# A change to a kernel

A Trainium2 kernel in raw Bass. Each change is traced through the code before it is run; then its result is given, and at the end why.

## The inputs

From the reference program:

~~~python
kernel_name = 'mk_flamingo_gated_d1_seqx_r8_04e664'
~~~

The reference program's inputs, by name, type and shape:

~~~text
x: float32 [32, 64, 512]
ctx_1024: float32 [32, 64, 128]
g_xattn: float32 [1]
g_ffn: float32 [1]
L0_xattn_Wq: float32 [64, 64]
L0_xattn_Wk: float32 [64, 64]
L0_xattn_Wv: float32 [64, 64]
L0_xattn_Wskip: float32 [64, 64]
L0_ffn_A: float32 [64, 16, 512]
L0_ffn_B: float32 [64, 512, 16]
L0_ffn_Wr: float32 [64, 512]
~~~

## The kernel

This version passes the check below. Parts that the changes do not touch are left out, as marked.

~~~python
from contextlib import ExitStack
import concourse.bass as bass
from concourse import mybir
F32 = mybir.dt.float32
F32R = mybir.dt.float32r
ALU = mybir.AluOpType
ACT = mybir.ActivationFunctionType
AX_X = mybir.AxisListType.X
P = 128
EPS = 1e-5
REPLACED = -3.0e38
FFN_SCALING = 32.0 / 16
class Tile:
    def __init__(self, number, rounds=None):
        self.number, self.rounds = number, rounds
    def __add__(self, k):
        return Tile(self.number + k, self.rounds)
    @property
    def parity(self):
        return self.number % 2
    def count(self, per_tile, more=0):
        fixed = per_tile * self.number + more
        return fixed if self.rounds is None else self.rounds * (2 * per_tile) + fixed
    def dma_count(self, more=0):
        fixed = 16 * (self.number // 2 + more)
        return fixed if self.rounds is None else self.rounds * 16 + fixed
def after(engine, semaphore, value):
    if not isinstance(value, int) or value > 0:
        engine.wait_ge(semaphore, value)
def after_apart(engine, semaphore, value):
    after(engine, semaphore, value)
    engine.nop(nofuse=True)
def flamingo_block(nc, x, ctx, g_xattn, g_ffn, Wq, Wk, Wv, Wskip, A, B, Wr, out):
    batches, C, N = x.shape
    M = ctx.shape[2]
    K, RANK, D = A.shape
    TILES = batches * C // P
    NCH = N // P
    DCH = D // P
    KR = K * RANK
    KCH = KR // P
    RPC = P // K
    TOP = 8
    H_BLOCKS = [(0, 6), (6, 12), (12, 17)]
    FIRST_FULL, LAST_FULL = 4, TILES - 3
    ROUNDS = (LAST_FULL - FIRST_FULL + 1) // 2
    x_t = x.rearrange("(t b) c n -> t (b c) n", b=2)
    out_t = out.rearrange("(t b) c n -> t (b c) n", b=2)
    ctx_t = ctx.rearrange("(t b) c m -> t (b c) m", b=2)
    A_v = A.rearrange("k (j r) d -> r k j d", r=RPC)
    B_v = B.rearrange("k d r -> k (d r)")
    with ExitStack() as stack:
        def sb(name, shape, dt=F32):
            return stack.enter_context(nc.sbuf_tensor(name, shape, dt))
        def bank(name):
            return stack.enter_context(nc.psum_tensor(name, [P, 512], F32))
        def sem(name):
            return stack.enter_context(nc.semaphore(name))
# ... lines 59 to 67 left out
        tanh_g = sb("tanh_g", [P, 2])
        qk_bd = sb("qk_bd", [P, P])
        wv_bd = sb("wv_bd", [P, P])
# ... lines 71 to 73 left out
        a_hi = sb("a_hi", [P, DCH, K + KR], F32R)
        a_lo = sb("a_lo", [P, DCH, K + KR], F32R)
# ... lines 76 to 79 left out
        ct = [sb(f"ct{u}", [P, M]) for u in range(2)]
        xn = sb("xn", [P, N])
        xn_hi = [sb(f"xn_hi{u}", [P, N], F32R) for u in range(2)]
        xn_lo = [sb(f"xn_lo{u}", [P, N], F32R) for u in range(2)]
        g_hi = [sb(f"g_hi{u}", [P, 2, M], F32R) for u in range(2)]
        g_lo = [sb(f"g_lo{u}", [P, 2, M], F32R) for u in range(2)]
        v_hi = [sb(f"v_hi{u}", [P, 2 * P], F32R) for u in range(2)]
        v_lo = [sb(f"v_lo{u}", [P, 2 * P], F32R) for u in range(2)]
# ... lines 88 to 97 left out
        x1 = [sb(f"x1_{u}", [P, N]) for u in range(2)]
        stats2 = sb("stats2", [P, 6])
        mean_var2 = sb("mean_var2", [P, 2])
        rstd2 = sb("rstd2", [P, 2])
        xf = sb("xf", [P, N])
# ... lines 103 to 118 left out
        ps_e = [bank("ps_e0"), bank("ps_e1")]
        ps_pt = bank("ps_pt")
        ps_yx = bank("ps_yx")
        ps_h = [bank("ps_h0"), bank("ps_h1"), bank("ps_h2")]
        ps_out = bank("ps_out")
        ps_gv = ps_h[2]
        qk_in = sem("qk_in")
        g_in = sem("g_in")
        vs_in = sem("vs_in")
        wr_in = sem("wr_in")
# ... lines 129 to 135 left out
        zeroed = sem("zeroed")
        qk_t = sem("qk_t")
        vs_t = sem("vs_t")
        wr_t = sem("wr_t")
        a_t = sem("a_t")
        qkv_ready = sem("qkv_ready")
        ws_ready = sem("ws_ready")
        wr_hi_made = sem("wr_hi_made")
        wr_lo_made = sem("wr_lo_made")
        a_hi_made = sem("a_hi_made")
        a_lo_made = sem("a_lo_made")
        b_hi_made = sem("b_hi_made")
        b_lo_made = sem("b_lo_made")
        gv_made = sem("gv_made")
        e_made = sem("e_made")
        pt_made = sem("pt_made")
        y_made = sem("y_made")
        xft_made = sem("xft_made")
        h_made = sem("h_made")
        hgt_made = sem("hgt_made")
        out_made = sem("out_made")
        gv_hi_made = sem("gv_hi_made")
        xn_hi_made = sem("xn_hi_made")
        exp_made = sem("exp_made")
        pt_hi_made = sem("pt_hi_made")
        xft_hi_made = sem("xft_hi_made")
        gate_exp_made = sem("gate_exp_made")
        hgt_hi_made = sem("hgt_hi_made")
        ln1_step = sem("ln1_step")
        xn_made = sem("xn_made")
        gv_lo_made = sem("gv_lo_made")
        max_made = sem("max_made")
        rec_made = sem("rec_made")
        pt_lo_made = sem("pt_lo_made")
        x1_made = sem("x1_made")
        ln2_step = sem("ln2_step")
        xf_made = sem("xf_made")
# ... lines 173 to 178 left out
        xn_lo_made = sem("xn_lo_made")
        norm_made = sem("norm_made")
        rstd2_step = sem("rstd2_step")
        def steps(engine, step):
            for i in range(FIRST_FULL):
                step(Tile(i), 0 <= i + 1 < TILES, 0 <= i < TILES, 0 <= i - 1 < TILES, 0 <= i - 2 < TILES)
            with engine.Fori(0, ROUNDS) as rounds:
                for u in range(2):
                    step(Tile(FIRST_FULL + u, rounds), True, True, True, True)
            for i in range(LAST_FULL + 1, TILES + 2):
                step(Tile(i), 0 <= i + 1 < TILES, 0 <= i < TILES, 0 <= i - 1 < TILES, 0 <= i - 2 < TILES)
        def is_step(i, number):
            return i.rounds is None and i.number == number
        a_banks = [ps_h[1], ps_out, ps_h[0]]
        A_GROUPS = 2 * DCH
        b_view = b_raw[:].rearrange("p c (d j r) -> p c j d r", j=KCH, r=RPC)
        def a_group(g):
            return g % DCH, g // DCH
        block = stack.enter_context(nc.Block())
        @block.sync
        def _(sp):
            def load_b(c):
                for r in range(RPC):
                    width = P * RANK - r
                    sp.dma_start(b_raw[r * K:(r + 1) * K, c, 0:width],
                                 B_v[:, c * P * RANK + r:c * P * RANK + r + width]).then_inc(b_in[c], 16)
            sp.dma_start(xt[0][:], x_t[0]).then_inc(x_in[0], 16)
            sp.dma_start(wq[:], Wq).then_inc(qk_in, 16)
            sp.dma_start(wk2[:], Wk.unsqueeze(1).to_broadcast([C, 2, C])).then_inc(qk_in, 16)
            sp.dma_start(wv2[:], Wv.unsqueeze(1).to_broadcast([C, 2, C])).then_inc(vs_in, 16)
            sp.dma_start(ct[0][:], ctx_t[0]).then_inc(ctx_in[0], 16)
            sp.dma_start(ws2[:], Wskip.unsqueeze(1).to_broadcast([C, 2, C])).then_inc(vs_in, 16)
            sp.dma_start(wr[:], Wr).then_inc(wr_in, 16)
            sp.dma_start(xt[1][:], x_t[1]).then_inc(x_in[1], 16)
            sp.dma_start(ct[1][:], ctx_t[1]).then_inc(ctx_in[1], 16)
            for r in range(RPC):
                sp.dma_start(a_raw[r * K:(r + 1) * K, :, :], A_v[r]).then_inc(a_in, 16)
            load_b(0)
            load_b(1)
            def step(i, prep, attend, middle, last):
                if attend and (i.rounds is not None or i.number + 2 < TILES):
                    after(sp, gv_made, i.count(1, 1))
                    t2 = (i + 2).count(1)
                    sp.dma_start(ct[i.parity][:], ctx_t[t2]).then_inc(ctx_in[i.parity], 16)
                if last:
                    after(sp, result_made, (i + -2).count(1, 1))
                    sp.dma_start(out_t[(i + -2).count(1)], result[i.parity][:]).then_inc(stored[i.parity], 16)
                if attend and (i.rounds is not None or i.number + 2 < TILES):
                    after(sp, x1_made, i.count(1, 1))
                    sp.dma_start(xt[i.parity][:], x_t[t2]).then_inc(x_in[i.parity], 16)
                if is_step(i, 0):
                    load_b(2)
                    load_b(3)
            steps(sp, step)
            for u in range(2):
                sp.wait_ge(stored[u], 16 * (TILES // 2))
        @block.gpsimd
        def _(pool):
            nc.gpsimd.memset(ident[:], 0.0).then_inc(const_made, 1)
            nc.gpsimd.memset(minus_half[:], -0.5).then_inc(const_made, 1)
            pool.wait_ge(const_made, 1)
            nc.gpsimd.affine_select(out=ident[:], in_=ident[:], compare_op=ALU.not_equal, fill=1.0, base=0,
                                    pattern=[[-1, P]], channel_multiplier=1).then_inc(const_made, 1)
            def split_b(c):
                pool.wait_ge(b_hi_made, c + 1)
                nc.gpsimd.tensor_tensor(b_lo[:, :, c * P:(c + 1) * P], b_view[:, c, :, :, 0],
                                        b_hi[:, :, c * P:(c + 1) * P].bitcast(F32), ALU.subtract).then_inc(b_lo_made, 1)
            def prepare(p):
                after_apart(pool, ln1_step, p.count(2, 2))
                nc.gpsimd.tensor_scalar(rstd1[:, 1:2], mean_var1[:, 1:2], EPS, None, ALU.add).then_inc(rstd1_step, 1)
                after(pool, rstd1_step, p.count(2, 1))
                nc.gpsimd.tensor_tensor(rstd1[:, 0:1], rstd1[:, 1:2], minus_half[:], ALU.pow).then_inc(rstd1_step, 1)
                after(pool, xn_hi_made, p.count(1, 1))
                nc.gpsimd.tensor_tensor(xn_lo[p.parity][:], xn[:], xn_hi[p.parity][:].bitcast(F32), ALU.subtract).then_inc(xn_lo_made, 1)
            prepare(Tile(0))
            def step(i, prep, attend, middle, last):
                if attend:
                    for s in range(2):
                        after(pool, rec_made, i.count(2, s + 1))
                        nc.gpsimd.tensor_tensor(prob_n[:, s], prob[:, s],
                                                prob_rec[:, s, :].unsqueeze(2).to_broadcast([P, 4, M]), ALU.mult).then_inc(norm_made, 1)
                if prep:
                    prepare(i + 1)
                if is_step(i, 1):
                    split_b(2)
                if attend:
                    after_apart(pool, ln2_step, i.count(2, 2))
                    nc.gpsimd.tensor_scalar(rstd2[:, 1:2], mean_var2[:, 1:2], EPS, None, ALU.add).then_inc(rstd2_step, 1)
                    after(pool, rstd2_step, i.count(2, 1))
                    nc.gpsimd.tensor_tensor(rstd2[:, 0:1], rstd2[:, 1:2], minus_half[:], ALU.pow).then_inc(rstd2_step, 1)
                if is_step(i, 0):
                    split_b(0)
                    split_b(1)
                if is_step(i, 1):
                    split_b(3)
            steps(pool, step)
        @block.scalar
        def _(act):
            for n, g in enumerate((g_xattn, g_ffn)):
                act.dma_start(gates_in[:, n:n + 1], g.rearrange("(a n) -> a n", a=1).to_broadcast([P, 1])).then_inc(g_in, 16)
            act.wait_ge(g_in, 32)
            nc.scalar.activation(tanh_g[:], gates_in[:], ACT.Tanh).then_inc(tanh_made, 1)
            def split_a(groups):
                for g in groups:
                    c, half = a_group(g)
                    col = K + half * 512
                    act.wait_ge(a_t, g + 1)
                    nc.scalar.activation(a_hi[:, c, col:col + 512], a_banks[g % 3][:], ACT.Copy).then_inc(a_hi_made, 1)
            def split_b(c):
                act.wait_ge(b_in[c], 16 * RPC)
                nc.scalar.activation(b_hi[:, :, c * P:(c + 1) * P], b_view[:, c, :, :, 0], ACT.Copy).then_inc(b_hi_made, 1)
            def split_xn(p):
                after(act, xn_made, p.count(1, 1))
                nc.scalar.activation(xn_hi[p.parity][:], xn[:], ACT.Copy).then_inc(xn_hi_made, 1)
            def split_gv(p):
                u = p.parity
                after(act, gv_made, p.count(1, 1))
                for b in range(2):
                    nc.scalar.activation(g_hi[u][b * C:(b + 1) * C, b, :], ps_gv[b * C:(b + 1) * C, 0:M], ACT.Copy)
                nc.scalar.activation(v_hi[u][:, 0:C], ps_gv[:, P:P + C], ACT.Copy)
                nc.scalar.activation(v_hi[u][:, P + C:2 * P], ps_gv[:, P + C:2 * P], ACT.Copy).then_inc(gv_hi_made, 1)
            split_xn(Tile(0))
            act.wait_ge(zeroed, 8)
            split_gv(Tile(0))
            act.wait_ge(wr_t, 1)
            nc.scalar.activation(a_hi[:, :, 0:K], ps_pt[:, 0:DCH * K].rearrange("p (c k) -> p c k", c=DCH), ACT.Copy).then_inc(wr_hi_made, 1)
            def step(i, prep, attend, middle, last):
                def exps(s):
                    after(act, max_made, i.count(2, s + 1))
                    after(act, norm_made, i.count(2, s - 1))
                    for q in range(4):
                        e = nc.scalar.activation(prob[:, s, q], ps_e[s][:, q * M:(q + 1) * M], ACT.Exp,
                                                 bias=minus_max[:, s, q:q + 1], accum_out=prob_sum[:, s, q:q + 1])
                    e.then_inc(exp_made, 1)
                def hgt_half(s):
                    after(act, hgt_made, (i + -2).count(2, s + 1))
                    nc.scalar.activation(hgt_hi[:, 4 * s:4 * s + 4], ps_h[s][:].rearrange("p (c t) -> p c t", c=4), ACT.Copy).then_inc(hgt_hi_made, 1)
                def pt_half(s):
                    after(act, pt_made, i.count(2, s + 1))
                    nc.scalar.activation(pt_hi[:, :, s * 256:(s + 1) * 256], ps_pt[:].rearrange("p (b n) -> p b n", b=2), ACT.Copy).then_inc(pt_hi_made, 1)
                def xft():
                    after(act, xft_made, (i + -1).count(1, 1))
                    nc.scalar.activation(xft_hi[:].rearrange("p c t -> p (c t)"), ps_yx[:], ACT.Copy).then_inc(xft_hi_made, 1)
                if is_step(i, 1):
                    xft()
                if last:
                    hgt_half(0)
                if attend:
                    exps(0)
                if last:
                    hgt_half(1)
                if attend:
                    exps(1)
                if is_step(i, 1):
                    split_a(range(6, A_GROUPS))
                if prep:
                    split_gv(i + 1)
                if attend:
                    pt_half(0)
                if middle and not is_step(i, 1):
                    xft()
                if is_step(i, 0):
                    split_a(range(0, 2))
                if prep:
                    split_xn(i + 1)
                if attend:
                    pt_half(1)
                if is_step(i, 0):
                    split_a(range(2, 6))
                    split_b(0)
                    split_b(1)
                if is_step(i, 1):
                    split_b(2)
                if middle:
                    after(act, top_step, (i + -1).count(9, 5))
                    nc.scalar.activation(gate_exp[:], scores[:], ACT.Exp, bias=minus_top[:]).then_inc(gate_exp_made, 1)
                if is_step(i, 1):
                    split_b(3)
            steps(act, step)
        @block.vector
        def _(dve):
            for u in range(2):
                nc.vector.memset(g_hi[u][:].bitcast(F32), 0.0).then_inc(zeroed, 1)
                nc.vector.memset(g_lo[u][:].bitcast(F32), 0.0).then_inc(zeroed, 1)
                nc.vector.memset(v_hi[u][:].bitcast(F32), 0.0).then_inc(zeroed, 1)
                nc.vector.memset(v_lo[u][:].bitcast(F32), 0.0).then_inc(zeroed, 1)
            nc.vector.memset(qk_bd[:], 0.0).then_inc(zeroed, 1)
            nc.vector.memset(wv_bd[:], 0.0).then_inc(zeroed, 1)
            nc.vector.memset(ws_bd[:], 0.0).then_inc(zeroed, 1)
            def split_a(groups):
                for g in groups:
                    c, half = a_group(g)
                    col = K + half * 512
                    dve.wait_ge(a_hi_made, g + 1)
                    nc.vector.tensor_tensor(a_lo[:, c, col:col + 512], a_banks[g % 3][:],
                                            a_hi[:, c, col:col + 512].bitcast(F32), ALU.subtract).then_inc(a_lo_made, 1)
            def split_gv(p):
                u = p.parity
                after(dve, gv_hi_made, p.count(1, 1))
                for b in range(2):
                    nc.vector.tensor_tensor(g_lo[u][b * C:(b + 1) * C, b, :], ps_gv[b * C:(b + 1) * C, 0:M],
                                            g_hi[u][b * C:(b + 1) * C, b, :].bitcast(F32), ALU.subtract)
                nc.vector.tensor_tensor(v_lo[u][:, 0:C], ps_gv[:, P:P + C], v_hi[u][:, 0:C].bitcast(F32), ALU.subtract)
                nc.vector.tensor_tensor(v_lo[u][:, P + C:2 * P], ps_gv[:, P + C:2 * P],
                                        v_hi[u][:, P + C:2 * P].bitcast(F32), ALU.subtract).then_inc(gv_lo_made, 1)
            def statistics(p):
                after(dve, x_in[p.parity], p.dma_count(1))
                nc.vector.bn_stats(stats1[:], xt[p.parity][:]).then_inc(ln1_step, 1)
                after_apart(dve, ln1_step, p.count(2, 1))
                nc.vector.bn_aggr(mean_var1[:], stats1[:]).then_inc(ln1_step, 1)
            def normalize(p):
                after(dve, rstd1_step, p.count(2, 2))
                after(dve, ln1_step, p.count(2, 2))
                after(dve, xn_lo_made, p.count(1))
                nc.vector.tensor_scalar(xn[:], xt[p.parity][:], mean_var1[:, 0:1], rstd1[:, 0:1], ALU.subtract, ALU.mult).then_inc(xn_made, 1)
            statistics(Tile(0))
            dve.wait_ge(zeroed, 11)
            dve.wait_ge(qk_t, 1)
            for b in range(2):
                own = slice(b * C, (b + 1) * C)
                nc.vector.tensor_scalar(qk_bd[own, own], ps_e[0][own, 0:C], float(C) ** -0.5, None, ALU.mult).then_inc(qkv_ready, 1)
            normalize(Tile(0))
            dve.wait_ge(tanh_made, 1)
            dve.wait_ge(vs_t, 1)
            for b in range(2):
                own = slice(b * C, (b + 1) * C)
                nc.vector.tensor_scalar(wv_bd[own, own], ps_e[1][own, 0:C], tanh_g[own, 0:1], None, ALU.mult).then_inc(qkv_ready, 1)
            for b in range(2):
                own = slice(b * C, (b + 1) * C)
                nc.vector.tensor_scalar(ws_bd[own, own], ps_e[1][own, C:2 * C], tanh_g[own, 0:1], None, ALU.mult).then_inc(ws_ready, 1)
            dve.wait_ge(ws_ready, 2)
            nc.vector.tensor_copy(ws_hi[:], ws_bd[:]).then_inc(ws_ready, 1)
            dve.wait_ge(ws_ready, 3)
            nc.vector.tensor_tensor(ws_lo[:], ws_bd[:], ws_hi[:].bitcast(F32), ALU.subtract).then_inc(ws_ready, 1)
            split_gv(Tile(0))
            dve.wait_ge(wr_hi_made, 1)
            nc.vector.tensor_tensor(a_lo[:, :, 0:K], ps_pt[:, 0:DCH * K].rearrange("p (c k) -> p c k", c=DCH),
                                    a_hi[:, :, 0:K].bitcast(F32), ALU.subtract).then_inc(wr_lo_made, 1)
            def step(i, prep, attend, middle, last):
                p, f, o = i + 1, i + -1, i + -2
                def gate_bank(t, s):
                    first, end = H_BLOCKS[s]
                    skip = 1 if s == 0 else 0
                    after(dve, h_made, t.count(3, s + 1))
                    after(dve, hgt_made, t.count(2, -1 if s == 0 else 0))
                    after(dve, top_step, t.count(9, 7))
                    n = end - first - skip
                    nc.vector.tensor_tensor(hg[:, (first + skip - 1) * K:(end - 1) * K].rearrange("p (r k) -> p r k", k=K),
                                            ps_h[s][:, skip * K:(end - first) * K].rearrange("p (r k) -> p r k", k=K),
                                            gate[:].unsqueeze(1).to_broadcast([P, n, K]), ALU.mult).then_inc(hg_made, 1)
                def hgt_half(s):
                    after(dve, hgt_hi_made, o.count(2, s + 1))
                    nc.vector.tensor_tensor(hgt_lo[:, 4 * s:4 * s + 4], ps_h[s][:].rearrange("p (c t) -> p c t", c=4),
                                            hgt_hi[:, 4 * s:4 * s + 4].bitcast(F32), ALU.subtract).then_inc(hgt_lo_made, 1)
                def largest(s):
                    after(dve, e_made, i.count(2, s + 1))
                    nc.vector.tensor_reduce(minus_max[:, s, :], ps_e[s][:].rearrange("p (q m) -> p q m", q=4),
                                            axis=AX_X, op=ALU.max, negate=True).then_inc(max_made, 1)
                def reciprocals(s):
                    after(dve, exp_made, i.count(2, s + 1))
                    nc.vector.reciprocal(prob_rec[:, s, :], prob_sum[:, s, :]).then_inc(rec_made, 1)
                def pt_half(s):
                    after(dve, pt_hi_made, i.count(2, s + 1))
                    half = slice(s * 256, (s + 1) * 256)
                    nc.vector.tensor_tensor(pt_lo[:, :, half], ps_pt[:].rearrange("p (b n) -> p b n", b=2),
                                            pt_hi[:, :, half].bitcast(F32), ALU.subtract).then_inc(pt_lo_made, 1)
                def xft():
                    after(dve, xft_hi_made, f.count(1, 1))
                    nc.vector.tensor_tensor(xft_lo[:].rearrange("p c t -> p (c t)"), ps_yx[:],
                                            xft_hi[:].rearrange("p c t -> p (c t)").bitcast(F32), ALU.subtract).then_inc(xft_lo_made, 1)
                if is_step(i, 1):
                    xft()
                if last:
                    gate_bank(o, 2)
                if attend:
                    largest(0)
                if last:
                    hgt_half(0)
                if attend:
                    largest(1)
                    reciprocals(0)
                if last:
                    hgt_half(1)
                if attend:
                    reciprocals(1)
                if is_step(i, 1):
                    split_a(range(6, A_GROUPS))
                if prep:
                    split_gv(p)
                    statistics(p)
                if attend:
                    pt_half(0)
# ... lines 471 to 486 left out
                if middle:
# ... lines 488 to 494 left out
                    nc.vector.max(top16[:, TOP:2 * TOP], scores_less8[:]).then_inc(top_step, 1)
                    nc.vector.tensor_scalar(minus_top[:], top16[:, 0:1], -1.0, None, ALU.mult).then_inc(top_step, 1)
                    after_apart(dve, top_step, f.count(9, 5))
                    nc.vector.match_replace(scores_less16[:], top16[:, TOP:2 * TOP], scores_less8[:], REPLACED).then_inc(top_step, 1)
# ... lines 499 to 505 left out
                    nc.vector.tensor_scalar(out_scale[f.parity][:], gate_rec[:], tanh_g[:, 1:2], FFN_SCALING,
                                            ALU.mult, ALU.mult).then_inc(top_step, 1)
                    gate_bank(f, 0)
                if attend:
                    after(dve, y_made, i.count(1, 1))
                    nc.vector.tensor_tensor(x1[i.parity][:], ps_yx[:], xt[i.parity][:], ALU.add).then_inc(x1_made, 1)
                    after(dve, x1_made, i.count(1, 1))
                    nc.vector.bn_stats(stats2[:], x1[i.parity][:]).then_inc(ln2_step, 1)
                    after_apart(dve, ln2_step, i.count(2, 1))
                    nc.vector.bn_aggr(mean_var2[:], stats2[:]).then_inc(ln2_step, 1)
                if is_step(i, 0):
                    split_a(range(4, 6))
                if middle:
                    gate_bank(f, 1)
                if attend:
                    after(dve, rstd2_step, i.count(2, 2))
                    after(dve, ln2_step, i.count(2, 2))
                    nc.vector.tensor_scalar(xf[:], x1[i.parity][:], mean_var2[:, 0:1], rstd2[:, 0:1], ALU.subtract, ALU.mult).then_inc(xf_made, 1)
            steps(dve, step)
        @block.tensor
        def _(pe):
            pe.wait_ge(const_made, 3)
            flat = "o b c -> o (b c)"
            pe.wait_ge(qk_in, 32)
            nc.tensor.matmul(ps_e[0][:, 0:C], wk2[:].rearrange(flat), wq[:], start=True, stop=True).then_inc(qk_t, 1)
            pe.wait_ge(vs_in, 32)
            nc.tensor.transpose(ps_e[1][:, 0:C], wv2[:].rearrange(flat), ident[0:C, 0:C])
            nc.tensor.transpose(ps_e[1][:, C:2 * C], ws2[:].rearrange(flat), ident[0:C, 0:C]).then_inc(vs_t, 1)
            def a_transposes(groups):
                pe.wait_ge(a_in, 16 * RPC)
                for g in groups:
                    if g >= 3:
                        pe.wait_ge(a_lo_made, g - 2)
                    c, half = a_group(g)
                    for j in range(4):
                        w = nc.tensor.transpose(a_banks[g % 3][:, j * P:(j + 1) * P],
                                                a_raw[:, 4 * half + j, c * P:(c + 1) * P], ident[:])
                    w.then_inc(a_t, 1)
            def context_products(p):
                after(pe, ctx_in[p.parity], p.dma_count(1))
                after(pe, gv_lo_made, p.count(1))
                nc.tensor.matmul(ps_gv[:, 0:M], qk_bd[:], ct[p.parity][:], start=True, stop=True)
                nc.tensor.matmul(ps_gv[:, P:2 * P], ct[p.parity][:], wv_bd[:], start=True, stop=True).then_inc(gv_made, 1)
            pe.wait_ge(zeroed, 11)
            pe.wait_ge(qkv_ready, 4)
            context_products(Tile(0))
            pe.wait_ge(wr_in, 16)
            for c in range(DCH):
                w = nc.tensor.transpose(ps_pt[:, c * K:(c + 1) * K], wr[:, c * P:(c + 1) * P], ident[0:K, 0:K])
            w.then_inc(wr_t, 1)
            def split_product(dst, hi_l, lo_l, hi_r, lo_r, start, stop):
                nc.tensor.matmul(dst, hi_l, hi_r, start=start, stop=False)
                nc.tensor.matmul(dst, hi_l, lo_r, start=False, stop=False)
                return nc.tensor.matmul(dst, lo_l, hi_r, start=False, stop=stop)
            def step(i, prep, attend, middle, last):
                p, f, o = i + 1, i + -1, i + -2
                u = i.parity
                def energies(s):
                    after(pe, exp_made, i.count(2, s - 1))
                    for q in range(2):
                        n = (2 * s + q) * P
                        w = split_product(ps_e[s][:, q * 2 * M:(q + 1) * 2 * M],
                                          xn_hi[u][:, n:n + P], xn_lo[u][:, n:n + P],
                                          g_hi[u][:].rearrange("p b m -> p (b m)"), g_lo[u][:].rearrange("p b m -> p (b m)"),
                                          True, True)
                    w.then_inc(e_made, 1)
                def prob_transposes(s):
                    after(pe, norm_made, i.count(2, s + 1))
                    after(pe, pt_lo_made, i.count(2, s))
                    for q in range(2):
                        for b in range(2):
                            w = nc.tensor.transpose(ps_pt[:, b * 256 + q * P:b * 256 + (q + 1) * P], prob_n[:, s, 2 * q + b, :], ident[:])
                    w.then_inc(pt_made, 1)
                def hg_transposes(s):
                    after(pe, hg_made, o.count(3, 2 + s))
                    for j in range(4):
                        w = nc.tensor.transpose(ps_h[s][:, j * P:(j + 1) * P], hg[:, (4 * s + j) * P:(4 * s + j + 1) * P], ident[:])
                    w.then_inc(hgt_made, 1)
                def out_half(s):
                    after(pe, hgt_lo_made, o.count(2, s + 1))
                    for j in range(4 * s, 4 * s + 4):
                        w = split_product(ps_out[:], hgt_hi[:, j], hgt_lo[:, j], b_hi[:, j], b_lo[:, j], j == 0, j == KCH - 1)
                    return w
                def h_bank(s):
                    first, end = H_BLOCKS[s]
                    cols = slice(first * K, end * K)
                    for c in range(DCH):
                        w = split_product(ps_h[s][:, 0:(end - first) * K], xft_hi[:, c], xft_lo[:, c],
                                          a_hi[:, c, cols], a_lo[:, c, cols], c == 0, c == DCH - 1)
                    w.then_inc(h_made, 1)
                def xf_transposes():
                    after(pe, xf_made, f.count(1, 1))
                    for c in range(NCH):
                        w = nc.tensor.transpose(ps_yx[:, c * P:(c + 1) * P], xf[:, c * P:(c + 1) * P], ident[:])
                    w.then_inc(xft_made, 1)
                def first_h_bank():
                    after(pe, xft_lo_made, f.count(1, 1))
                    after(pe, hgt_lo_made, f.count(2, -1))
                    h_bank(0)
                def second_h_bank():
                    after(pe, hgt_lo_made, f.count(2, 0))
                    h_bank(1)
                if last:
                    hg_transposes(0)
                if is_step(i, 1):
                    xf_transposes()
                if attend:
                    after(pe, xn_lo_made, i.count(1, 1))
                    after(pe, gv_lo_made, i.count(1, 1))
                    energies(0)
                    energies(1)
                if last:
                    hg_transposes(1)
                if is_step(i, 1):
                    a_transposes(range(6, A_GROUPS))
                if prep:
                    context_products(p)
                if is_step(i, 1):
                    pe.wait_ge(wr_lo_made, 1)
                    pe.wait_ge(a_lo_made, 6)
                    first_h_bank()
                if last:
                    if is_step(i, 2):
                        pe.wait_ge(b_lo_made, DCH)
                    after(pe, result_made, o.count(1))
                    out_half(0)
                if attend:
                    if is_step(i, 0):
                        pe.wait_ge(wr_lo_made, 1)
                    prob_transposes(0)
                if is_step(i, 1):
                    pe.wait_ge(a_lo_made, A_GROUPS)
                    second_h_bank()
                if is_step(i, 0):
                    a_transposes(range(0, 2))
                if middle and not is_step(i, 1):
                    xf_transposes()
                if last:
                    out_half(1).then_inc(out_made, 1)
                if attend:
                    prob_transposes(1)
                if is_step(i, 0):
                    a_transposes(range(2, 6))
                    pe.wait_ge(ws_ready, 4)
                if middle and not is_step(i, 1):
                    first_h_bank()
                if attend:
                    after(pe, xft_lo_made, i.count(1))
                    split_product(ps_yx[:], ws_hi[:], ws_lo[:], xn_hi[u][:], xn_lo[u][:], True, False)
                    after(pe, pt_lo_made, i.count(2, 2))
                    for b in range(2):
                        half = slice(b * P, (b + 1) * P)
                        w = split_product(ps_yx[:], v_hi[u][:, half], v_lo[u][:, half], pt_hi[:, b], pt_lo[:, b], False, b == 1)
                    w.then_inc(y_made, 1)
                if middle:
                    if not is_step(i, 1):
                        second_h_bank()
                    if prep:
                        after(pe, gv_lo_made, p.count(1, 1))
                    h_bank(2)
            steps(pe, step)
INPUTS = ["x", "ctx_1024", "g_xattn", "g_ffn", "L0_xattn_Wq", "L0_xattn_Wk", "L0_xattn_Wv", "L0_xattn_Wskip",
          "L0_ffn_A", "L0_ffn_B", "L0_ffn_Wr"]
def kernel(**inputs):
# ... lines 670 to 674 left out
    for name in INPUTS:
        a = np.ascontiguousarray(inputs[name])
        arrays[f"in_{name}"] = a
        args.append(nc.dram_tensor(f"in_{name}", a.shape, mybir.dt.from_np(a.dtype), kind="ExternalInput").ap())
    out = nc.dram_tensor("out_x", arrays["in_x"].shape, F32, kind="ExternalOutput").ap()
# ... lines 680 to 683 left out
~~~

## The check

Each version is built for the chip and then run in the instruction-level simulator with its race detector on. The run must end, and the outputs must be finite and agree with the reference within bounds. A version can fail by a data race, a semaphore race, a deadlock, NaN or inf, wrong values, a read of memory that it has not written, or a refusal by the build. The simulator fills memory that was never written with NaN and refuses most reads of bytes that still belong to an earlier tile.

## Change 1, to the kernel above

~~~diff
--- before.py
+++ after.py
@@ -43,6 +43,7 @@
     TOP = 8
     H_BLOCKS = [(0, 6), (6, 12), (12, 17)]
     FIRST_FULL, LAST_FULL = 4, TILES - 3
+    PREPARED = 2
     ROUNDS = (LAST_FULL - FIRST_FULL + 1) // 2
     x_t = x.rearrange("(t b) c n -> t (b c) n", b=2)
     out_t = out.rearrange("(t b) c n -> t (b c) n", b=2)
@@ -122,6 +123,7 @@
         ps_h = [bank("ps_h0"), bank("ps_h1"), bank("ps_h2")]
         ps_out = bank("ps_out")
         ps_gv = ps_h[2]
+        v_blocks = "p (q c) -> p q c"
         qk_in = sem("qk_in")
         g_in = sem("g_in")
         vs_in = sem("vs_in")
@@ -138,7 +140,8 @@
         vs_t = sem("vs_t")
         wr_t = sem("wr_t")
         a_t = sem("a_t")
-        qkv_ready = sem("qkv_ready")
+        qk_ready = sem("qk_ready")
+        wv_ready = sem("wv_ready")
         ws_ready = sem("ws_ready")
         wr_hi_made = sem("wr_hi_made")
         wr_lo_made = sem("wr_lo_made")
@@ -146,7 +149,8 @@
         a_lo_made = sem("a_lo_made")
         b_hi_made = sem("b_hi_made")
         b_lo_made = sem("b_lo_made")
-        gv_made = sem("gv_made")
+        g_made = sem("g_made")
+        v_made = sem("v_made")
         e_made = sem("e_made")
         pt_made = sem("pt_made")
         y_made = sem("y_made")
@@ -154,7 +158,8 @@
         h_made = sem("h_made")
         hgt_made = sem("hgt_made")
         out_made = sem("out_made")
-        gv_hi_made = sem("gv_hi_made")
+        g_hi_made = sem("g_hi_made")
+        v_hi_made = sem("v_hi_made")
         xn_hi_made = sem("xn_hi_made")
         exp_made = sem("exp_made")
         pt_hi_made = sem("pt_hi_made")
@@ -163,7 +168,8 @@
         hgt_hi_made = sem("hgt_hi_made")
         ln1_step = sem("ln1_step")
         xn_made = sem("xn_made")
-        gv_lo_made = sem("gv_lo_made")
+        g_lo_made = sem("g_lo_made")
+        v_lo_made = sem("v_lo_made")
         max_made = sem("max_made")
         rec_made = sem("rec_made")
         pt_lo_made = sem("pt_lo_made")
@@ -181,12 +187,12 @@
         rstd2_step = sem("rstd2_step")
         def steps(engine, step):
             for i in range(FIRST_FULL):
-                step(Tile(i), 0 <= i + 1 < TILES, 0 <= i < TILES, 0 <= i - 1 < TILES, 0 <= i - 2 < TILES)
+                step(Tile(i), PREPARED <= i + 1 < TILES, 0 <= i < TILES, 0 <= i - 1 < TILES, 0 <= i - 2 < TILES)
             with engine.Fori(0, ROUNDS) as rounds:
                 for u in range(2):
                     step(Tile(FIRST_FULL + u, rounds), True, True, True, True)
             for i in range(LAST_FULL + 1, TILES + 2):
-                step(Tile(i), 0 <= i + 1 < TILES, 0 <= i < TILES, 0 <= i - 1 < TILES, 0 <= i - 2 < TILES)
+                step(Tile(i), PREPARED <= i + 1 < TILES, 0 <= i < TILES, 0 <= i - 1 < TILES, 0 <= i - 2 < TILES)
         def is_step(i, number):
             return i.rounds is None and i.number == number
         a_banks = [ps_h[1], ps_out, ps_h[0]]
@@ -217,7 +223,7 @@
             load_b(1)
             def step(i, prep, attend, middle, last):
                 if attend and (i.rounds is not None or i.number + 2 < TILES):
-                    after(sp, gv_made, i.count(1, 1))
+                    after(sp, v_made, i.count(1, 1))
                     t2 = (i + 2).count(1)
                     sp.dma_start(ct[i.parity][:], ctx_t[t2]).then_inc(ctx_in[i.parity], 16)
                 if last:
@@ -243,14 +249,17 @@
                 pool.wait_ge(b_hi_made, c + 1)
                 nc.gpsimd.tensor_tensor(b_lo[:, :, c * P:(c + 1) * P], b_view[:, c, :, :, 0],
                                         b_hi[:, :, c * P:(c + 1) * P].bitcast(F32), ALU.subtract).then_inc(b_lo_made, 1)
-            def prepare(p):
+            def inverse_deviation(p):
                 after_apart(pool, ln1_step, p.count(2, 2))
                 nc.gpsimd.tensor_scalar(rstd1[:, 1:2], mean_var1[:, 1:2], EPS, None, ALU.add).then_inc(rstd1_step, 1)
                 after(pool, rstd1_step, p.count(2, 1))
                 nc.gpsimd.tensor_tensor(rstd1[:, 0:1], rstd1[:, 1:2], minus_half[:], ALU.pow).then_inc(rstd1_step, 1)
+            def split_xn(p):
                 after(pool, xn_hi_made, p.count(1, 1))
                 nc.gpsimd.tensor_tensor(xn_lo[p.parity][:], xn[:], xn_hi[p.parity][:].bitcast(F32), ALU.subtract).then_inc(xn_lo_made, 1)
-            prepare(Tile(0))
+            inverse_deviation(Tile(0))
+            inverse_deviation(Tile(1))
+            split_xn(Tile(1))
             def step(i, prep, attend, middle, last):
                 if attend:
                     for s in range(2):
@@ -258,7 +267,8 @@
                         nc.gpsimd.tensor_tensor(prob_n[:, s], prob[:, s],
                                                 prob_rec[:, s, :].unsqueeze(2).to_broadcast([P, 4, M]), ALU.mult).then_inc(norm_made, 1)
                 if prep:
-                    prepare(i + 1)
+                    inverse_deviation(i + 1)
+                    split_xn(i + 1)
                 if is_step(i, 1):
                     split_b(2)
                 if attend:
@@ -290,18 +300,24 @@
             def split_xn(p):
                 after(act, xn_made, p.count(1, 1))
                 nc.scalar.activation(xn_hi[p.parity][:], xn[:], ACT.Copy).then_inc(xn_hi_made, 1)
-            def split_gv(p):
-                u = p.parity
-                after(act, gv_made, p.count(1, 1))
+            def split_g(p, bank):
+                after(act, g_made, p.count(1, 1))
                 for b in range(2):
-                    nc.scalar.activation(g_hi[u][b * C:(b + 1) * C, b, :], ps_gv[b * C:(b + 1) * C, 0:M], ACT.Copy)
-                nc.scalar.activation(v_hi[u][:, 0:C], ps_gv[:, P:P + C], ACT.Copy)
-                nc.scalar.activation(v_hi[u][:, P + C:2 * P], ps_gv[:, P + C:2 * P], ACT.Copy).then_inc(gv_hi_made, 1)
+                    g = nc.scalar.activation(g_hi[p.parity][b * C:(b + 1) * C, b, :], bank[b * C:(b + 1) * C, 0:M], ACT.Copy)
+                g.then_inc(g_hi_made, 1)
+            def split_v(p, bank):
+                after(act, v_made, p.count(1, 1))
+                nc.scalar.activation(v_hi[p.parity][:].rearrange(v_blocks, c=C)[:, ::3, :],
+                                     bank[:, P:2 * P].rearrange(v_blocks, c=C), ACT.Copy).then_inc(v_hi_made, 1)
+            act.wait_ge(zeroed, 8)
             split_xn(Tile(0))
-            act.wait_ge(zeroed, 8)
-            split_gv(Tile(0))
+            split_g(Tile(0), ps_h[2])
+            split_g(Tile(1), ps_h[1])
+            split_v(Tile(0), ps_out)
             act.wait_ge(wr_t, 1)
             nc.scalar.activation(a_hi[:, :, 0:K], ps_pt[:, 0:DCH * K].rearrange("p (c k) -> p c k", c=DCH), ACT.Copy).then_inc(wr_hi_made, 1)
+            split_xn(Tile(1))
+            split_v(Tile(1), ps_h[0])
             def step(i, prep, attend, middle, last):
                 def exps(s):
                     after(act, max_made, i.count(2, s + 1))
@@ -319,20 +335,22 @@
                 def xft():
                     after(act, xft_made, (i + -1).count(1, 1))
                     nc.scalar.activation(xft_hi[:].rearrange("p c t -> p (c t)"), ps_yx[:], ACT.Copy).then_inc(xft_hi_made, 1)
+                if last:
+                    hgt_half(0)
+                if attend:
+                    exps(0)
+                if last:
+                    hgt_half(1)
                 if is_step(i, 1):
                     xft()
-                if last:
-                    hgt_half(0)
-                if attend:
-                    exps(0)
-                if last:
-                    hgt_half(1)
                 if attend:
                     exps(1)
                 if is_step(i, 1):
                     split_a(range(6, A_GROUPS))
                 if prep:
-                    split_gv(i + 1)
+                    after(act, v_made, (i + 1).count(1, 1))
+                    split_g(i + 1, ps_gv)
+                    split_v(i + 1, ps_gv)
                 if attend:
                     pt_half(0)
                 if middle and not is_step(i, 1):
@@ -372,15 +390,14 @@
                     dve.wait_ge(a_hi_made, g + 1)
                     nc.vector.tensor_tensor(a_lo[:, c, col:col + 512], a_banks[g % 3][:],
                                             a_hi[:, c, col:col + 512].bitcast(F32), ALU.subtract).then_inc(a_lo_made, 1)
-            def split_gv(p):
-                u = p.parity
-                after(dve, gv_hi_made, p.count(1, 1))
+            def split_g(p, bank):
                 for b in range(2):
-                    nc.vector.tensor_tensor(g_lo[u][b * C:(b + 1) * C, b, :], ps_gv[b * C:(b + 1) * C, 0:M],
-                                            g_hi[u][b * C:(b + 1) * C, b, :].bitcast(F32), ALU.subtract)
-                nc.vector.tensor_tensor(v_lo[u][:, 0:C], ps_gv[:, P:P + C], v_hi[u][:, 0:C].bitcast(F32), ALU.subtract)
-                nc.vector.tensor_tensor(v_lo[u][:, P + C:2 * P], ps_gv[:, P + C:2 * P],
-                                        v_hi[u][:, P + C:2 * P].bitcast(F32), ALU.subtract).then_inc(gv_lo_made, 1)
+                    own = slice(b * C, (b + 1) * C)
+                    g = nc.vector.tensor_tensor(g_lo[p.parity][own, b, :], bank[own, 0:M], g_hi[p.parity][own, b, :].bitcast(F32), ALU.subtract)
+                g.then_inc(g_lo_made, 1)
+            def split_v(p, bank):
+                nc.vector.tensor_tensor(v_lo[p.parity][:].rearrange(v_blocks, c=C)[:, ::3, :], bank[:, P:2 * P].rearrange(v_blocks, c=C),
+                                        v_hi[p.parity][:].bitcast(F32).rearrange(v_blocks, c=C)[:, ::3, :], ALU.subtract).then_inc(v_lo_made, 1)
             def statistics(p):
                 after(dve, x_in[p.parity], p.dma_count(1))
                 nc.vector.bn_stats(stats1[:], xt[p.parity][:]).then_inc(ln1_step, 1)
@@ -396,24 +413,36 @@
             dve.wait_ge(qk_t, 1)
             for b in range(2):
                 own = slice(b * C, (b + 1) * C)
-                nc.vector.tensor_scalar(qk_bd[own, own], ps_e[0][own, 0:C], float(C) ** -0.5, None, ALU.mult).then_inc(qkv_ready, 1)
+                nc.vector.tensor_scalar(qk_bd[own, own], ps_e[0][own, 0:C], float(C) ** -0.5, None, ALU.mult).then_inc(qk_ready, 1)
             normalize(Tile(0))
+            dve.wait_ge(g_hi_made, 1)
+            split_g(Tile(0), ps_h[2])
+            dve.wait_ge(xn_hi_made, 1)
+            nc.vector.tensor_tensor(xn_lo[0][:], xn[:], xn_hi[0][:].bitcast(F32), ALU.subtract).then_inc(xn_lo_made, 1)
             dve.wait_ge(tanh_made, 1)
             dve.wait_ge(vs_t, 1)
             for b in range(2):
                 own = slice(b * C, (b + 1) * C)
-                nc.vector.tensor_scalar(wv_bd[own, own], ps_e[1][own, 0:C], tanh_g[own, 0:1], None, ALU.mult).then_inc(qkv_ready, 1)
+                nc.vector.tensor_scalar(wv_bd[own, own], ps_e[1][own, 0:C], tanh_g[own, 0:1], None, ALU.mult).then_inc(wv_ready, 1)
             for b in range(2):
                 own = slice(b * C, (b + 1) * C)
                 nc.vector.tensor_scalar(ws_bd[own, own], ps_e[1][own, C:2 * C], tanh_g[own, 0:1], None, ALU.mult).then_inc(ws_ready, 1)
+            statistics(Tile(1))
+            dve.wait_ge(g_hi_made, 2)
+            split_g(Tile(1), ps_h[1])
+            normalize(Tile(1))
             dve.wait_ge(ws_ready, 2)
             nc.vector.tensor_copy(ws_hi[:], ws_bd[:]).then_inc(ws_ready, 1)
             dve.wait_ge(ws_ready, 3)
             nc.vector.tensor_tensor(ws_lo[:], ws_bd[:], ws_hi[:].bitcast(F32), ALU.subtract).then_inc(ws_ready, 1)
-            split_gv(Tile(0))
-            dve.wait_ge(wr_hi_made, 1)
-            nc.vector.tensor_tensor(a_lo[:, :, 0:K], ps_pt[:, 0:DCH * K].rearrange("p (c k) -> p c k", c=DCH),
-                                    a_hi[:, :, 0:K].bitcast(F32), ALU.subtract).then_inc(wr_lo_made, 1)
+            def rest_of_setup():
+                dve.wait_ge(v_hi_made, 1)
+                split_v(Tile(0), ps_out)
+                dve.wait_ge(wr_hi_made, 1)
+                nc.vector.tensor_tensor(a_lo[:, :, 0:K], ps_pt[:, 0:DCH * K].rearrange("p (c k) -> p c k", c=DCH),
+                                        a_hi[:, :, 0:K].bitcast(F32), ALU.subtract).then_inc(wr_lo_made, 1)
+                dve.wait_ge(v_hi_made, 2)
+                split_v(Tile(1), ps_h[0])
             def step(i, prep, attend, middle, last):
                 p, f, o = i + 1, i + -1, i + -2
                 def gate_bank(t, s):
@@ -446,16 +475,27 @@
                     after(dve, xft_hi_made, f.count(1, 1))
                     nc.vector.tensor_tensor(xft_lo[:].rearrange("p c t -> p (c t)"), ps_yx[:],
                                             xft_hi[:].rearrange("p c t -> p (c t)").bitcast(F32), ALU.subtract).then_inc(xft_lo_made, 1)
+                def normalize_x1():
+                    after(dve, rstd2_step, f.count(2, 2))
+                    after(dve, ln2_step, f.count(2, 2))
+                    nc.vector.tensor_scalar(xf[:], x1[f.parity][:], mean_var2[:, 0:1], rstd2[:, 0:1], ALU.subtract, ALU.mult).then_inc(xf_made, 1)
+                if last:
+                    gate_bank(o, 2)
+                if middle and not is_step(i, 1):
+                    normalize_x1()
+                if attend:
+                    largest(0)
+                if is_step(i, 1):
+                    normalize_x1()
+                if last:
+                    hgt_half(0)
+                if attend:
+                    largest(1)
+                if is_step(i, 0):
+                    rest_of_setup()
                 if is_step(i, 1):
                     xft()
-                if last:
-                    gate_bank(o, 2)
-                if attend:
-                    largest(0)
-                if last:
-                    hgt_half(0)
-                if attend:
-                    largest(1)
+                if attend:
                     reciprocals(0)
                 if last:
                     hgt_half(1)
@@ -464,7 +504,9 @@
                 if is_step(i, 1):
                     split_a(range(6, A_GROUPS))
                 if prep:
-                    split_gv(p)
+                    after(dve, v_hi_made, p.count(1, 1))
+                    split_g(p, ps_gv)
+                    split_v(p, ps_gv)
                     statistics(p)
                 if attend:
                     pt_half(0)
@@ -509,18 +551,15 @@
                 if attend:
                     after(dve, y_made, i.count(1, 1))
                     nc.vector.tensor_tensor(x1[i.parity][:], ps_yx[:], xt[i.parity][:], ALU.add).then_inc(x1_made, 1)
+                if middle:
+                    gate_bank(f, 1)
+                if attend:
                     after(dve, x1_made, i.count(1, 1))
                     nc.vector.bn_stats(stats2[:], x1[i.parity][:]).then_inc(ln2_step, 1)
                     after_apart(dve, ln2_step, i.count(2, 1))
                     nc.vector.bn_aggr(mean_var2[:], stats2[:]).then_inc(ln2_step, 1)
                 if is_step(i, 0):
                     split_a(range(4, 6))
-                if middle:
-                    gate_bank(f, 1)
-                if attend:
-                    after(dve, rstd2_step, i.count(2, 2))
-                    after(dve, ln2_step, i.count(2, 2))
-                    nc.vector.tensor_scalar(xf[:], x1[i.parity][:], mean_var2[:, 0:1], rstd2[:, 0:1], ALU.subtract, ALU.mult).then_inc(xf_made, 1)
             steps(dve, step)
         @block.tensor
         def _(pe):
@@ -541,18 +580,23 @@
                         w = nc.tensor.transpose(a_banks[g % 3][:, j * P:(j + 1) * P],
                                                 a_raw[:, 4 * half + j, c * P:(c + 1) * P], ident[:])
                     w.then_inc(a_t, 1)
-            def context_products(p):
+            def g_product(p, bank):
                 after(pe, ctx_in[p.parity], p.dma_count(1))
-                after(pe, gv_lo_made, p.count(1))
-                nc.tensor.matmul(ps_gv[:, 0:M], qk_bd[:], ct[p.parity][:], start=True, stop=True)
-                nc.tensor.matmul(ps_gv[:, P:2 * P], ct[p.parity][:], wv_bd[:], start=True, stop=True).then_inc(gv_made, 1)
-            pe.wait_ge(zeroed, 11)
-            pe.wait_ge(qkv_ready, 4)
-            context_products(Tile(0))
+                nc.tensor.matmul(bank[:, 0:M], qk_bd[:], ct[p.parity][:], start=True, stop=True).then_inc(g_made, 1)
+            def v_product(p, bank):
+                nc.tensor.matmul(bank[:, P:2 * P], ct[p.parity][:], wv_bd[:], start=True, stop=True).then_inc(v_made, 1)
+            pe.wait_ge(qk_ready, 2)
+            g_product(Tile(0), ps_h[2])
+            g_product(Tile(1), ps_h[1])
+            pe.wait_ge(wv_ready, 2)
+            v_product(Tile(0), ps_out)
             pe.wait_ge(wr_in, 16)
             for c in range(DCH):
                 w = nc.tensor.transpose(ps_pt[:, c * K:(c + 1) * K], wr[:, c * P:(c + 1) * P], ident[0:K, 0:K])
             w.then_inc(wr_t, 1)
+            v_product(Tile(1), ps_h[0])
+            pe.wait_ge(zeroed, 11)
+            pe.wait_ge(ws_ready, 2)
             def split_product(dst, hi_l, lo_l, hi_r, lo_r, start, stop):
                 nc.tensor.matmul(dst, hi_l, hi_r, start=start, stop=False)
                 nc.tensor.matmul(dst, hi_l, lo_r, start=False, stop=False)
@@ -607,19 +651,23 @@
                     h_bank(1)
                 if last:
                     hg_transposes(0)
-                if is_step(i, 1):
-                    xf_transposes()
                 if attend:
                     after(pe, xn_lo_made, i.count(1, 1))
-                    after(pe, gv_lo_made, i.count(1, 1))
+                    after(pe, g_lo_made, i.count(1, 1))
                     energies(0)
                     energies(1)
+                if is_step(i, 1):
+                    xf_transposes()
                 if last:
                     hg_transposes(1)
                 if is_step(i, 1):
                     a_transposes(range(6, A_GROUPS))
                 if prep:
-                    context_products(p)
+                    after(pe, v_lo_made, p.count(1))
+                    g_product(p, ps_gv)
+                    v_product(p, ps_gv)
+                if middle and not is_step(i, 1):
+                    xf_transposes()
                 if is_step(i, 1):
                     pe.wait_ge(wr_lo_made, 1)
                     pe.wait_ge(a_lo_made, 6)
@@ -637,9 +685,8 @@
                     pe.wait_ge(a_lo_made, A_GROUPS)
                     second_h_bank()
                 if is_step(i, 0):
+                    pe.wait_ge(v_lo_made, 2)
                     a_transposes(range(0, 2))
-                if middle and not is_step(i, 1):
-                    xf_transposes()
                 if last:
                     out_half(1).then_inc(out_made, 1)
                 if attend:
@@ -652,6 +699,7 @@
                 if attend:
                     after(pe, xft_lo_made, i.count(1))
                     split_product(ps_yx[:], ws_hi[:], ws_lo[:], xn_hi[u][:], xn_lo[u][:], True, False)
+                    after(pe, v_lo_made, i.count(1, 1))
                     after(pe, pt_lo_made, i.count(2, 2))
                     for b in range(2):
                         half = slice(b * P, (b + 1) * P)
@@ -661,7 +709,7 @@
                     if not is_step(i, 1):
                         second_h_bank()
                     if prep:
-                        after(pe, gv_lo_made, p.count(1, 1))
+                        after(pe, v_lo_made, p.count(1, 1))
                     h_bank(2)
             steps(pe, step)
 INPUTS = ["x", "ctx_1024", "g_xattn", "g_ffn", "L0_xattn_Wq", "L0_xattn_Wk", "L0_xattn_Wv", "L0_xattn_Wskip",
~~~

### Trace

1. The diff, in order.
- Constants: `PREPARED = 2`, and the string `v_blocks`.
- Semaphores: `qkv_ready`, `gv_made`, `gv_hi_made` and `gv_lo_made` are each split in two.
- `steps`: `prep` is false at step 0, so tile 1 moves into setup.
- SP: the `ct` reload waits on `v_made`.
- Pool: `prepare` is split; tile 0's `xn_lo` leaves Pool.
- ACT: `split_g`/`split_v` take a bank; `v_hi` is written by one strided operand; step 1's `xft` moves after `exps(0)`.
- DVE: tile 0's `xn_lo` and tile 1's statistics and normalization join setup; `rest_of_setup` sits in step 0; `normalize_x1` runs one step later; `gate_bank(f, 1)` moves before `bn_stats`.
- PE: separate `g_product` and `v_product` use ps_h[2], ps_h[1], ps_out and ps_h[0]; `xf_transposes` and several waits move.

2. Operand shapes. `v_hi` is 256 columns, C is 64, so q is 4 and `[:, ::3, :]` picks blocks 0 and 3: columns 0:64 and 192:256, the old `0:C` and `P + C:2 * P`. The bank side P:2P gives two blocks of 64, so both sides are [128, 2, 64]. The DVE subtract has one PSUM and one SBUF input, which the Trainium skill allows (at most one PSUM tensor input). Start partitions stay 0.

3. Setup semaphores. PE computes g(0) and g(1) after `qk_ready` 2. Does the lost `zeroed` wait expose `qk_bd`? DVE waits `zeroed` 11 before writing it, and `qk_ready` follows; `wv_bd` is covered likewise through `wv_ready`. PE still waits `zeroed` 11 before the steps. ACT waits `zeroed` 8 before any g_hi or v_hi write, and the first eight increments are those memsets.

4. Setup cycle search.
- DVE: statistics(0), qk_bd, normalize(0) (Pool gives rstd1_step 2), `g_hi_made` 1, `xn_hi_made` 1, then wv_bd.
- ACT reaches `split_xn(0)` on xn_made 1 and `split_g(0)` on g_made 1; PE needs qk_ready 2 and ctx_in[0] 16, behind its waits for const_made 3, qk_in 32 and vs_in 32, which Pool and the loads raise. Neither depends on later DVE work.
- `g_hi_made` 2 needs g(1), which needs ctx_in[1] 16, loaded by SP unconditionally.
- `split_v(0)` needs v_made 1, after wv_ready 2, which DVE issues before waiting on g_hi_made 2.
- normalize(1) needs rstd1_step 4; Pool's `inverse_deviation(Tile(1))` needs ln1_step 4 from statistics(1).
- ACT's `split_xn(1)` needs xn_made 2, and DVE does not wait for anything after it on ACT until step 0. No cycle.

5. Does `xn_lo_made`, now raised by DVE and by Pool, race? DVE raises it to 1 and waits `xn_lo_made` >= 1 in normalize(1). That raises xn_made to 2; ACT raises xn_hi_made to 2; only then does Pool raise xn_lo_made to 2. The chain orders the increments. The overwrite of `xn` by normalize(1) also follows ACT's read (`dve.wait_ge(xn_hi_made, 1)`) and DVE's own subtract.

6. rstd1 and mean_var1 for tile 1. Could Pool overwrite rstd1 while normalize(0) reads it? Pool's first write waits ln1_step 4, from statistics(1), which comes later than normalize(0) on VectorE's strict FIFO queue. Pool's pow(0) was already awaited by normalize(0) through rstd1_step 2, so rewriting column 1 is ordered too.

7. PSUM in setup. g(0), g(1), v(0) and v(1) lie in four different banks, so no PE write meets an ACT read. ACT reads after g_made/v_made and DVE reads after g_hi_made/v_hi_made. ps_e[1] holds the vs transposes until `ws_ready` 2, which PE now waits for before energies. ps_e[0] is released by qk_ready 2. At step 0, `pe.wait_ge(v_lo_made, 2)` stands before `a_transposes(range(0, 2))` into ps_h[1] and ps_out; group 2 into ps_h[0] follows it. ps_h[1]'s g(1) was read earlier on DVE, before either v_lo.

8. Step 0. PE: energies need xn_lo_made 1 and g_lo_made 1, both met in setup. DVE: largest(0), largest(1), then `rest_of_setup`, needing v_hi_made 1, wr_hi_made 1 and v_hi_made 2, all issued by ACT before its first exps. PE's prob_transposes(0) waits wr_lo_made 1, so ps_pt is free. y needs ws_ready 4 and v_lo_made 1. Closed.

9. Steady-state ps_gv. At step 1, p = 2: PE waits v_lo_made 2, then writes g and v. Could ACT read g while v is still being written to the same bank? `after(act, v_made, (i + 1).count(1, 1))`, here 3, stands before `split_g`. DVE waits v_hi_made 3, which trails the g_hi activations on ACT's FIFO. h_bank(2) waits v_lo_made 3. From step 2, hg_transposes(1) waits on hg_made 3o+3 before PE overwrites gate_bank(o, 2)'s bank. In the loop with Tile(5, rounds), the count is 2·rounds + 6; matching increments are one per step. At i = TILES-1, prep is false and so is the extra wait.

10. Tile 2's buffers. SP reloads ct[0] after v_made 1; g(0) precedes v(0) on PE, whose matmuls complete in program order as the skill states. g_product(2) waits ctx_in[0] 32. v_hi[0] is rewritten only after v_made 3, behind y(0) on PE; g_hi[0] is behind energies(0). xn_hi[0] follows normalize(2), hence x1(0) and y_made 1. The call of normalize in the middle of step is partly left out: DVE, step.

11. The moved `normalize_x1`. Is xf overwritten while PE still transposes it? At step i DVE first runs gate_bank(i-2, 2), waiting h_made 3(i-2)+3, raised by h_bank(2) at PE's step i-1, after that step's xf_transposes. At step 1 xf is new; at step TILES `last` holds and gate_bank still precedes. It uses f's counts: at i = 2, rstd2_step 4 and ln2_step 4. The next bn_aggr and Pool's next rstd2 write come after it through DVE order and ln2_step. x1[f.parity] is not rewritten until step i+1.

12. Step 1 cycle search. PE: energies(0) and (1) need exp_made 1 and 2 from step 0; then xf_transposes needs xf_made 1. DVE: largest(0) on e_made 3, normalize_x1, largest(1), xft, reciprocals. ACT: exps(0) on max_made 3, xft on xft_made 1, exps(1) on max_made 4. DVE's xft wants xft_hi_made 1, and ACT reaches that after exps(0). No loop.

13. Later steps. xf_transposes now precede out_half(0); xf_made comes from DVE's second item, which waits only on the previous step. ps_yx was drained by x1 of tile f, earlier than xf_made. y still waits xft_lo_made i. gate_bank(f, 1) waits h_made 3f+2, issued by PE right after y with no dependence on bn_stats, and x1_made is still awaited before bn_stats. Pool's rstd2 work blocks nobody within the same step.

14. Weighing. No certain fault appears. The riskiest new access is the reuse of ps_h[1], ps_out and ps_h[0] for setup products, closed by `pe.wait_ge(v_lo_made, 2)`; next is the shared xn_lo_made, closed by the chain in step 5. Remaining doubt lies in the unprinted DVE lines. The forecast is a pass.

Verdict before the run: it passes the check (chance of passing: 87 in 100).

### Result

The version passed the check.

## Why change 1 passed

A near version failed with a data race:

~~~text
PsumBankConflict: PSUM bank conflict (core 0): PE WRITE(ps_e1) and the earlier DVE READ(ps_e1) both use PSUM bank 1, partitions 0-31, and nothing orders them: the earlier instruction is DVE instruction #22 and engine PE is only synchronized with DVE instructions through #21.
Prior Instruction I-681 : DVE TensorScalarPtr out=[dt.float32@ws_bd_set:[[128, 64], [1, 64]]] in=[dt.float32@ps_e1_set+64:[[512, 64], [1, 64]], dt.float32@tanh_g_set:[[2, 64], [1, 1]]] op0=AluOpType.mult reverse0=False op1=AluOpType.bypass reverse1=False apply_transpose=False is_tensor_scalar_addr=False is_scalar_tensor_tensor=False is_tensor_tensor_scan=False negate_second_output=False  update:S[ws_ready]++1
[cut]
~~~

From that version to this one:

~~~diff
--- before.py
+++ after.py
@@ -349,4 +349,5 @@
                     split_a(range(6, A_GROUPS))
                 if prep:
+                    after(act, v_made, (i + 1).count(1, 1))
                     split_g(i + 1, ps_gv)
                     split_v(i + 1, ps_gv)
@@ -596,4 +597,5 @@
             v_product(Tile(1), ps_h[0])
             pe.wait_ge(zeroed, 11)
+            pe.wait_ge(ws_ready, 2)
             def split_product(dst, hi_l, lo_l, hi_r, lo_r, start, stop):
                 nc.tensor.matmul(dst, hi_l, hi_r, start=start, stop=False)
~~~

The easiest place to break was bank `ps_e1`. Setup puts the transposes of `wv2` and `ws2` there. DVE reads them into `wv_bd` and `ws_bd`, and `energies(1)` then has PE overwrite the bank.

In the passing kernel before the change, `after(pe, gv_lo_made, i.count(1, 1))` protected it, because `split_gv(Tile(0))` came after the `ws_bd` reads on DVE. Now energies wait for `g_lo_made` 1, raised before the `wv_bd` and `ws_bd` reads, so that wait no longer covers them. `pe.wait_ge(ws_ready, 2)` does: the two `ws_bd` instructions are its first two increments.

The near version lacks that line. Its message names a PE write of `ps_e1` against DVE #22, whose output is `ws_bd` and whose input is `ps_e1_set+64`. PE was synchronized only through #21, consistent with the second `wv_bd` write and `wv_ready` 2. The PE instruction is cut off; likely it is the first matmul of `energies(1)`.

The rule is in the message, and the Trainium skill states it too: two engines on one bank and quadrant need an order.

The other differing line, `after(act, v_made, (i + 1).count(1, 1))`, keeps ACT from reading g while PE writes v into the same bank. The printed run does not show that fault; without that line alone: not run.

On a chip. No chip run of this version is shown, and a pass in the simulator leaves that open.

The trace in hindsight. The forecast was right. Step 7 decided it: it named the transposes in `ps_e[1]` and the wait for `ws_ready` 2 before energies. Step 9 closed the other differing line, g against v in `ps_gv`.

One number can be misread. Step 9, "with Tile(5, rounds), the count is 2·rounds + 6", holds where Tile(5, rounds) is the prepared tile `i + 1`, in the step of Tile(4, rounds); in the step of Tile(5, rounds) itself, `(i + 1).count(1, 1)` is 2·rounds + 7.

Step 10's `normalize(2)` call lies in left-out DVE lines, as the step admitted. The pass settles in the simulator the doubt about those lines and the cycle searches of steps 4 and 12.

To carry over. When one semaphore is split and its early half is signalled sooner, list every PSUM read that the old, later increment also covered, and find a wait that still covers each before the bank's next write.
